# A change to a kernel

A Trainium2 kernel in Tile. Each change is traced through the code before it is run; then its result is given, and at the end why.

## The inputs

From the reference program:

~~~python
kernel_name = 'mk_macaron_d1_jaxref_r4_37a46c'
_drawn_inputs = setup_inputs
def setup_inputs(seed: int=0):
    np.random.seed(seed)
    _w = jnp.asarray
    def _L0_attn_setup():
        import jax, jax.numpy as jnp
        import numpy as np
        H = 16
        def _split_heads(t):
            B, N, D = t.shape
            return t.reshape(B, N, H, D // H).transpose(0, 2, 1, 3)
        key = jax.random.key(seed)
        ks = jax.random.split(key, 9)
        B, N, D = (4, 1024, 256)
        mk = lambda k, shape: jax.random.normal(k, shape, dtype=jnp.float32) * 0.02
        return {'x': jax.random.normal(ks[0], (B, N, D), dtype=jnp.float32), 'Wq': mk(ks[1], (D, D)), 'bq': mk(ks[2], (D,)), 'Wk': mk(ks[3], (D, D)), 'bk': mk(ks[4], (D,)), 'Wv': mk(ks[5], (D, D)), 'bv': mk(ks[6], (D,)), 'Wo': mk(ks[7], (D, D)), 'bo': mk(ks[8], (D,))}
    _L0_attn_in = _L0_attn_setup()
    def _L0_ffn_setup():
        import jax, jax.numpy as jnp
        import numpy as np
        E = 8
        K = 2
        CF = 1.25
        key = jax.random.key(seed)
        kx, kr, kg, ku, kd = jax.random.split(key, 5)
        D, F = (256, 1024)
        x = jax.random.normal(kx, (4, 512, D), dtype=jnp.float32)
        router_w = 0.02 * jax.random.normal(kr, (E, D), dtype=jnp.float32)
        wg = jax.random.normal(kg, (E, D, F), dtype=jnp.float32) / np.sqrt(D)
        wu = jax.random.normal(ku, (E, D, F), dtype=jnp.float32) / np.sqrt(D)
        wd = jax.random.normal(kd, (E, F, D), dtype=jnp.float32) / np.sqrt(F)
        return {'x': x, 'router_w': router_w, 'wg': wg, 'wu': wu, 'wd': wd}
    _L0_ffn_in = _L0_ffn_setup()
    _d = {'L0_attn_x': _L0_attn_in['x'], 'L0_attn_Wq': _L0_attn_in['Wq'], 'L0_attn_bq': _L0_attn_in['bq'], 'L0_attn_Wk': _L0_attn_in['Wk'], 'L0_attn_bk': _L0_attn_in['bk'], 'L0_attn_Wv': _L0_attn_in['Wv'], 'L0_attn_bv': _L0_attn_in['bv'], 'L0_attn_Wo': _L0_attn_in['Wo'], 'L0_attn_bo': _L0_attn_in['bo'], 'L0_ffn_router_w': _L0_ffn_in['router_w'], 'L0_ffn_wg': _L0_ffn_in['wg'], 'L0_ffn_wu': _L0_ffn_in['wu'], 'L0_ffn_wd': _L0_ffn_in['wd']}
    _x0 = _d['L0_attn_x']
    _d['L0_attn_x'] = jax.random.normal(jax.random.fold_in(jax.random.key(seed), 1), (4, 2048, 256), dtype=_x0.dtype)
    del _x0
    return _d
def setup_inputs(seed=0):
    import zlib
    import numpy as np
    out = dict(_drawn_inputs(seed))
    spreads = {}
    factors = {'L0_attn_Wq': 26.057,
     'L0_attn_bq': 200.0,
     'L0_attn_Wv': 8.0,
     'L0_attn_bv': 5.917,
     'L0_attn_Wo': 6.276}
    for name, (base, spread) in spreads.items():
        noise = np.random.default_rng([zlib.crc32(name.encode()), seed]).standard_normal(out[name].shape)
        drawn = base * np.exp(spread * noise) if base else spread * noise
        out[name] = jnp.asarray(drawn.astype(out[name].dtype))
    for name, factor in factors.items():
        out[name] = (out[name] * factor).astype(out[name].dtype)
    return out
~~~

## The kernel

This version passes the check below. Parts that the changes do not touch are left out, as marked.

~~~python
from contextlib import ExitStack
from itertools import chain
import concourse.bass as bass
import concourse.tile as tile
from concourse import mybir
from concourse.masks import make_identity
from concourse._compat import with_exitstack
F32 = mybir.dt.float32
F16 = mybir.dt.float16
I16 = mybir.dt.int16
I32 = mybir.dt.int32
AF = mybir.ActivationFunctionType
ALU = mybir.AluOpType
AX = mybir.AxisListType
PSUM = bass.MemoryType.PSUM
DRAM = bass.MemoryType.DRAM
P = 128
# ... lines 18 to 37 left out
):
    nc = tc.nc
    B, N, D = x_in.shape
    E, _, F = wg.shape
    NJ = N // P
    T = B * NJ
    DC = D // P
    FC = F // P
    CAP = max(1, int(1.25 * B * N / E))
    ST = CAP // P
# ... lines 48 to 50 left out
    const = ctx.enter_context(tc.tile_pool(name="const", bufs=1))
# ... lines 52 to 62 left out
    GT = T // (P // E)
    ident = const.tile([P, P], F32, name="ident")
    make_identity(nc, ident)
    ones = const.tile([P, P], F32, name="ones")
    nc.gpsimd.memset(ones, 1.0)
    row_of_ones = ones[:, :1].to_broadcast([P, GT * P])
    before = const.tile([P, P], F32, name="before")
    nc.gpsimd.affine_select(
        out=before, in_=ones, compare_op=ALU.is_gt, fill=0.0, base=0, pattern=[[1, P]], channel_multiplier=-1
    )
    heads = const.tile([P, P], F32, name="heads")
    nc.gpsimd.affine_select(
        out=heads, in_=ones, compare_op=ALU.is_ge, fill=0.0, base=0,
        pattern=[[-16, P // 16], [0, 16]], channel_multiplier=1,
    )
    nc.gpsimd.affine_select(
        out=heads, in_=heads, compare_op=ALU.is_ge, fill=0.0, base=15,
        pattern=[[16, P // 16], [0, 16]], channel_multiplier=-1,
    )
    rev = const.tile([P, E], F32, name="rev")
    nc.gpsimd.iota(rev, pattern=[[-1, E]], base=E, channel_multiplier=0, allow_small_or_imprecise_dtypes=True)
    count = const.tile([P, P], I16, name="count")
    nc.gpsimd.iota(count, pattern=[[1, P]], base=0, channel_multiplier=0)
    counts = const.tile([P, P, TG], I16, name="counts")
    nc.gpsimd.iota(counts, pattern=[[1, P], [0, TG]], base=0, channel_multiplier=0)
    from_below = const.tile([P, P + 1], F32, name="from_below")
    nc.gpsimd.iota(
        from_below, pattern=[[1, P + 1]], base=-1, channel_multiplier=0, allow_small_or_imprecise_dtypes=True
    )
    row_in = const.tile([P, 1], F32, name="row_in")
    nc.gpsimd.iota(row_in, pattern=[[0, 1]], base=0, channel_multiplier=1, allow_small_or_imprecise_dtypes=True)
    row_of = const.tile([P, T], F16, name="row_of")
    nc.gpsimd.iota(row_of, pattern=[[P, T]], base=0, channel_multiplier=0, allow_small_or_imprecise_dtypes=True)
    group = const.tile([P, P], F16, name="group")
    nc.gpsimd.tensor_copy(group, heads)
    ahead = const.tile([P, P], F16, name="ahead")
    nc.gpsimd.tensor_tensor(ahead, heads, before, ALU.mult)
    PAIR = 2
    SEG = P // PAIR
    half_of = const.tile([P, P], F16, name="half_of")
    nc.gpsimd.memset(half_of, 1.0)
    nc.gpsimd.affine_select(
        out=half_of, in_=half_of, compare_op=ALU.is_ge, fill=0.0, base=0,
        pattern=[[-SEG, PAIR], [0, SEG]], channel_multiplier=1,
    )
    nc.gpsimd.affine_select(
# ... lines 109 to 124 stand in the diff
    nc.gpsimd.memset(half_nowhere, (-1.0 - NOWHERE) / SEG)
    signs_short = const.tile([P, 1], F32, name="signs_short")
    nc.gpsimd.memset(signs_short, B * N - 2.0 * CAP + 1.0)
    minus_half = const.tile([P, 1], F32, name="minus_half")
    nc.gpsimd.memset(minus_half, -0.5)
    a_half = const.tile([P, 1], F32, name="a_half")
    nc.gpsimd.memset(a_half, 0.5)
    cap_part = const.tile([P, 1], F16, name="cap_part")
    nc.gpsimd.memset(cap_part, CAP * E / float(P))
    nowhere_part = const.tile([P, 1], F16, name="nowhere_part")
    nc.gpsimd.memset(nowhere_part, (-1.0 - NOWHERE) * E / P)
    minus_group = const.tile([P, P], F16, name="minus_group")
# ... lines 137 to 142 stand in the diff
    shift = const.tile([P, T], F32, name="shift")
    slot_lo = const.tile([P, E, T], I16, name="slot_lo")
    slot_hi = const.tile([P, E, T], I16, name="slot_hi")
    behind_lo = const.tile([P, E, T], F32, name="behind_lo")
    key2 = const.tile([P, GT * P], F32, name="key2")
    thr = const.tile([P, 1], F32, name="thr")
    found = const.tile([P, 1], F32, name="found")
    verdict = const.tile([P, 1], F32, name="verdict")
    scratch = const.tile([P, 2, GT * P], F16, name="scratch")
    signs = const.tile([P, 1], F16, name="signs")
# ... lines 153 to 160 left out
    def stay_busy(ps, n, cols=BANK):
        for _ in range(n):
            nc.tensor.matmul(ps[:, :cols], ident, row_of_ones[:, :cols], start=True, stop=True)
    def spread(ap, shape):
        return ap.to_broadcast(shape)
    def deviation(var, n, pool, dst, scale=1.0):
        ve = pool.tile([P, NJ], F32, tag="ve", name="ve", bufs=4)
        nc.gpsimd.tensor_scalar(ve[:, :n], var, scale, EPS, ALU.mult, ALU.add)
        nc.gpsimd.tensor_tensor(dst, ve[:, :n], spread(minus_half, [P, n]), ALU.pow)
    def norm_of(st, ts, pool):
        n = ts.stop - ts.start
        me, mo, ve, vo = (st[:, ts, k] for k in (1, 4, 2, 5))
# ... lines 173 to 175 left out
        nc.vector.tensor_tensor(d, me, mo, ALU.subtract)
# ... lines 177 to 179 left out
        deviation(v, n, pool, rstd[:, ts], 1.0 / D)
        nc.gpsimd.tensor_tensor(s, me, mo, ALU.add)
        nc.gpsimd.tensor_scalar(s, s, -0.5, None, ALU.mult)
        nc.gpsimd.tensor_tensor(shift[:, ts], s, rstd[:, ts], ALU.mult)
    def choose(xw, w, w0, ts, pool):
        n = ts.stop - ts.start
        full = [P, n, E]
        def new(name):
            return pool.tile([P, max(n, NJ), E], F32, tag=name, name=name, bufs=2 if n < T else 1)[:, :n, :]
        def small(name):
            return pool.tile([P, max(n, NJ)], F32, tag=name, name=name, bufs=2 if n < T else 1)[:, :n]
        def tt(o, a, b, op):
            nc.vector.tensor_tensor(o, a, b, op)
        def stt(o, a, c, b, op0, op1):
            nc.vector.scalar_tensor_tensor(o, a, c, b, op0, op1)
        def tok(a):
            return spread(a.unsqueeze(2), full)
        revs = spread(rev.unsqueeze(1), full)
        ex, tmp, p0, p1 = new("ex"), new("tmp"), new("p0"), new("p1")
        mx, rs, b1, sm = small("mx"), small("rs"), small("b1"), small("sm")
        tt(ex, xw[:, ts, D : D + E], tok(rstd[:, ts]), ALU.mult)
        yield
        nc.vector.tensor_reduce(mx, ex, AX.X, ALU.max)
        tt(ex, ex, tok(mx), ALU.subtract)
        nc.scalar.activation(ex, ex, AF.Exp)
        yield
        stt(tmp, ex, 1.0, revs, ALU.is_equal, ALU.mult)
        nc.vector.tensor_reduce(mx, tmp, AX.X, ALU.max)
        yield
        tt(p0, tmp, tok(mx), ALU.is_equal)
        nc.vector.tensor_reduce(sm, ex, AX.X, ALU.add)
        yield
        stt(ex, p0, -2.0, ex, ALU.mult, ALU.add)
        nc.vector.reciprocal(rs, sm)
        yield
        nc.vector.tensor_reduce(b1, ex, AX.X, ALU.max)
        tt(tmp, ex, tok(b1), ALU.is_equal)
        yield
        tt(tmp, tmp, revs, ALU.mult)
        tt(b1, b1, rs, ALU.mult)
        yield
        nc.vector.tensor_reduce(mx, tmp, AX.X, ALU.max)
        stt(sm, rs, 1e-6, b1, ALU.add, ALU.add)
        yield
        tt(p1, tmp, tok(mx), ALU.is_equal)
        nc.vector.reciprocal(sm, sm)
        yield
        tt(p1, p1, ex, ALU.mult)
        tt(rs, rs, sm, ALU.mult)
        yield
# ... lines 230 to 236 stand in the diff
            nc.scalar.activation(factor, by_token, AF.Sign)
            nc.scalar.mul(halves, by_token, 0.5)
        else:
            nc.gpsimd.tensor_scalar(halves, by_token, 0.5, None, ALU.mult)
            nc.gpsimd.tensor_scalar(factor, by_token, 0.0, None, ALU.is_gt)
        nc.gpsimd.tensor_tensor(by, factor, tok(shift[:, ts]), ALU.mult)
        nc.gpsimd.tensor_tensor(factor, factor, tok(rstd[:, ts]), ALU.mult)
    def write_rows(xw, to, ts):
        nc.sync.dma_start(out=tiles_of(to)[:, ts, :], in_=xw[:, ts, :])
    class Rest:
        def __init__(self, w, pool, ppool, tag):
            self.w, self.left = w, self.steps()
# ... lines 249 to 251 left out
        def step(self):
            next(self.left, None)
        def bank(self, name):
            return self.ppool.tile([P, BANK], F32, tag=self.tag, name=name, bufs=1)
        def search(self, key, unit, bits=15):
            nc.vector.memset(thr, unit * (0.5 - (1 << (bits - 1))))
            for n in range(bits):
                with nc.allow_low_precision(reason="sums of at most 512 signs are exact in half floats"):
                    nc.scalar.activation(
                        scratch[:, 0, :], key, AF.Sign, bias=thr, scale=1.0, accum_out=signs
                    )
                yield
                ps = self.bank("many")
                nc.tensor.matmul(ps[:, :1], group, signs, start=True, stop=True)
                nc.scalar.activation(verdict, ps[:, :1], AF.Sign, bias=signs_short, scale=1.0)
                last = n == bits - 1
                nc.scalar.activation(
                    thr, verdict, AF.Identity, bias=thr, scale=-unit * (0.5 if last else float(1 << (bits - 2 - n)))
                )
            nc.scalar.mul(found, thr, -1.0)
        def steps(self):
            ps = self.ppool.tile([P, GT, P], F32, tag="turn", name="turn", bufs=1)
            by_group = self.w.rearrange("p e (g r) -> p r (e g)", r=GT)
            for r in range(GT):
# ... lines 276 to 285 stand in the diff
            yield
            yield from self.search(key2, 1.0)
            yield
            tie, above = scratch[:, 0, :], scratch[:, 1, :]
            parts = self.pool.tile([P, 2], F16, name="parts")
            nc.vector.tensor_scalar(tie, key2, found, 0.0, ALU.is_equal, ALU.add, accum_out=parts[:, 1:2])
            nc.vector.tensor_scalar(above, key2, found, 0.0, ALU.is_gt, ALU.add, accum_out=parts[:, 0:1])
            yield
            cnt = self.bank("all")
            for k, sums in enumerate((
                ((group, cap_part), (minus_ahead, parts[:, 1:2]), (minus_group, parts[:, 0:1])),
                ((group, nowhere_part), (ahead, parts[:, 1:2]), (ahead, parts[:, 0:1])),
            )):
                for n, (a, b) in enumerate(sums):
                    nc.tensor.matmul(cnt[:, k : k + 1], a, b, start=(n == 0), stop=(n == 2))
            St = key2
            nc.vector.tensor_tensor_scan(St, row_of_ones, tie, 0.0, ALU.mult, ALU.add)
            nums = self.pool.tile([P, 2], F32, name="nums")
            need_t, off = (nums[:, k : k + 1] for k in range(2))
            nc.vector.tensor_copy(nums, cnt[:, :2])
            yield
            nc.vector.scalar_tensor_tensor(tie, St, need_t, tie, ALU.is_le, ALU.mult)
            nc.vector.tensor_tensor(above, above, tie, ALU.add)
            nc.vector.scalar_tensor_tensor(off, need_t, 0.0, off, ALU.min, ALU.add)
            yield
            nc.vector.tensor_tensor_scan(St, row_of_ones, above, 0.0, ALU.mult, ALU.add)
            nc.vector.scalar_tensor_tensor(St, St, off, above, ALU.add, ALU.mult)
            yield
            ps = self.bank("back").rearrange("p (r q) -> p r q", r=GT)
            for r in range(GT):
                nc.tensor.transpose(ps[:, r, :], St[:, r * P : (r + 1) * P], ident)
            slot = tie.bitcast(I16)
            nc.vector.tensor_scalar(
                slot.rearrange("p (q r) -> p q r", r=GT), ps.rearrange("p r q -> p q r"),
                float(NOWHERE), None, ALU.add,
            )
            rest = slice(PAIR * T, E * T)
            nc.vector.tensor_scalar(
                slot_hi.rearrange("p e t -> p (e t)")[:, rest], slot[:, rest], 7, None, ALU.logical_shift_right
            )
            nc.vector.tensor_scalar(
                slot_lo.rearrange("p e t -> p (e t)")[:, rest], slot[:, rest], P - 1, None, ALU.bitwise_and
            )
            nc.scalar.activation(behind_lo[:, PAIR:, :], slot_lo[:, PAIR:, :], AF.Identity, bias=a_half, scale=-1.0)
            yield
    def route(w0, rest, pool, ppool, beside=iter(())):
        def new(name, dtype=F16):
# ... lines 333 to 361 stand in the diff
        cnt = ppool.tile([P, 2], F32, tag="cnt", name="all", bufs=2)
        for k, sums in enumerate((
            ((half_of, half_cap), (minus_half_ahead, parts[:, 1:2]), (minus_half_of, parts[:, 0:1])),
            ((half_of, half_nowhere), (half_ahead, parts[:, 1:2]), (half_ahead, parts[:, 0:1])),
        )):
            for n, (a, b) in enumerate(sums):
                nc.tensor.matmul(cnt[:, k : k + 1], a, b, start=(n == 0), stop=(n == 2))
        place, nums = new("place", F32), one("nums", n=2)
        need_t, off = (nums[:, k : k + 1] for k in range(2))
        nc.vector.tensor_tensor_scan(place, row_of_ones[:, :P], tie, 0.0, ALU.mult, ALU.add)
        rest.step()
        nc.vector.tensor_copy(nums, cnt)
        nc.vector.scalar_tensor_tensor(tie, place, need_t, tie, ALU.is_le, ALU.mult)
        nc.vector.tensor_tensor(above, above, tie, ALU.add)
        nc.vector.scalar_tensor_tensor(off, need_t, 0.0, off, ALU.min, ALU.add)
        nc.vector.tensor_tensor_scan(place, row_of_ones[:, :P], above, 0.0, ALU.mult, ALU.add)
        nc.vector.scalar_tensor_tensor(place, place, off, above, ALU.add, ALU.mult)
        ps = ppool.tile([P, P], F32, tag="cnt", name="back", bufs=2)
        nc.tensor.transpose(ps, place, ident)
        slot = new("slot", I16)
        nc.vector.tensor_scalar(slot, ps, float(NOWHERE), None, ALU.add)
        first = slice(0, PAIR)
        nc.vector.tensor_scalar(
            slot_hi[:, first, :].rearrange("p e t -> p (e t)"), slot, 7, None, ALU.logical_shift_right
        )
        nc.vector.tensor_scalar(slot_lo[:, first, :].rearrange("p e t -> p (e t)"), slot, P - 1, None, ALU.bitwise_and)
        rest.step()
        nc.scalar.activation(behind_lo[:, first, :], slot_lo[:, first, :], AF.Identity, bias=a_half, scale=-1.0)
    class RowList:
        def __init__(self, e, pool, ppool, waited_for=False):
# ... lines 392 to 394 left out
        def high(self):
            hi = self.pool.tile([P, T * HI], F16, tag="hi", name="hi", bufs=1)
            hv = self.pool.tile([P, 2 * T * HI], F16, tag="hv", name="hv", bufs=1)
            at = slot_hi[:, self.e, :]
            if self.waited_for:
                shape = [P, HI, T // TG, TG]
                nc.vector.tensor_tensor(
                    hi.rearrange("p (i g t) -> p i g t", g=T // TG, t=TG),
                    spread(counts[:, :HI, :].unsqueeze(2), shape),
                    spread(at.rearrange("p (g t) -> p g t", t=TG).unsqueeze(1), shape), ALU.is_equal,
                )
                hv = hv.rearrange("p (k i t) -> p k i t", k=2, t=T)
                shape, hi = [P, HI, T], hi.rearrange("p (i t) -> p i t", t=T)
                nc.scalar.mul(hv[:, 0, :, :], hi, row_in)
                nc.vector.tensor_tensor(hv[:, 1, :, :], hi, spread(row_of.unsqueeze(1), shape), ALU.mult)
                self.hv = hv.rearrange("p k i t -> p t k i")
            else:
                shape, hi = [P, T, HI], hi.rearrange("p (t i) -> p t i", i=HI)
                nc.vector.tensor_tensor(
                    hi, spread(count[:, :HI].unsqueeze(1), shape), spread(at.unsqueeze(2), shape), ALU.is_equal
# ... lines 415 to 417 left out
                nc.vector.tensor_tensor(self.hv[:, :, 1, :], hi, spread(row_of.unsqueeze(2), shape), ALU.mult)
        def begin(self):
            self.ps = self.ppool.tile([P, BANK], F32, tag="one", name="ix", bufs=1)[:, : self.cols]
        def low(self, g):
            lo = self.pool.tile([P, TG * (P + 1)], F16, tag="lo", name="lo", bufs=8)
            if self.waited_for:
                at = slot_lo[:, self.e, g * TG : (g + 1) * TG]
                lo = lo[:, : TG * P].rearrange("p (s t) -> p s t", t=TG)
                nc.vector.tensor_tensor(lo, counts, spread(at.unsqueeze(1), [P, P, TG]), ALU.is_equal)
# ... lines 427 to 432 left out
        def products(self, g):
            lo = self.lo.pop(g)
            for t in range(g * TG, (g + 1) * TG):
                q = slice(t % Q * 32, t % Q * 32 + 32)
                nc.tensor.matmul(
                    self.ps[q, :], self.hv[:, t, :, :], lo[:, t % TG, :],
                    start=(t < Q), stop=(t >= T - Q),
                )
        def sum(self):
            self.sums = self.pool.tile([P, P], F32, tag="sums", name="sums", bufs=1)
            if self.waited_for:
                nc.scalar.copy(self.sums, self.ps)
            else:
                to = self.pool.tile([P, P + 1], F32, tag="to", name="to", bufs=1)
                nc.scalar.mul(to, self.ps, 0.5)
                nc.vector.tensor_tensor(self.sums, to[:, 1:], to[:, :P], ALU.subtract)
        def end(self):
            self.ps = self.ppool.tile([P, BANK], F32, tag="one", name="ixT", bufs=1)[:, :P]
            nc.tensor.transpose(self.ps, self.sums, ident)
            ixf = self.pool.tile([P, HI], F32, tag="ixf", name="ixf", bufs=2)
            nc.vector.tensor_reduce(ixf, self.ps.rearrange("p (g i) -> p i g", i=HI), AX.X, ALU.add)
            ix = self.pool.tile([P, HI], I32, tag="ixs", name="ixs", bufs=3)
# ... lines 455 to 471 left out
    def weight_sums(engine, e, wpool, weights, ws, *which):
        if e >= E:
            return
        for m in which:
# ... lines 476 to 479 left out
            for to, a, b, op in (
                (0, a21, a22, ALU.add), (1, o[:, m, 0, :], a11, ALU.subtract),
                (2, a11, a21, ALU.subtract), (3, a12, o[:, m, 1, :], ALU.subtract),
            ):
                engine.tensor_tensor(o[:, m, to, :], a, b, op)
                yield
    def experts(name, src, dst, wait_for, rest, weights, ws, wpool, lpool, pool, ppool):
        PER = ST // CH
        NL = T // TG
# ... lines 489 to 504 left out
        def norm(k, *tiles):
            for i in tiles:
                if k < len(chunks):
                    e, r = chunks[k][0], got[k][i]
                    row = r[:, 0:D]
                    by, of = (r[:, D + j * E + e : D + j * E + e + 1] for j in (1, 2))
                    if k == 0 and i % 2:
                        nc.vector.tensor_scalar(row, row, by, of, ALU.mult, ALU.add)
                    else:
                        nc.scalar.activation(row, row, AF.Identity, bias=of, scale=by)
        def turn(k, q):
# ... lines 516 to 520 left out
            ps = ppool.tile([P, BANK], F32, tag="tr", name="tr", bufs=1)
            for i in range(i0, i1):
                nc.tensor.transpose(
                    ps[:, (i - i0) * P : (i - i0 + 1) * P], got[k][i][:, c * P : (c + 1) * P], ident
                )
            nc.scalar.copy(turned[k][:, c, i0 * P : i1 * P], ps[:, : (i1 - i0) * P])
        def tt(o, a, b, op):
            nc.vector.tensor_tensor(o, a, b, op)
# ... lines 529 to 533 left out
        def sum_of_wd(k, j):
# ... lines 535 to 542 left out
            of = ((a21, a22, ALU.add), (o[:, 0], a11, ALU.subtract), (a11, a21, ALU.subtract),
                  (a12, o[:, 1], ALU.subtract))
            tt(o[:, j], *of[j])
        def sums_of_h(k, op, hq, hT):
            if k == len(chunks) - 1:
                return
            op(hT[:, 0, :], hq[:, 3, :], hq[:, 1, :], ALU.subtract)
            op(hq[:, 1, :], hq[:, 1, :], hq[:, 0, :], ALU.subtract)
            op(hT[:, 1, :], hq[:, 3, :], hq[:, 1, :], ALU.subtract)
            op(hT[:, 2, :], hq[:, 2, :], hT[:, 1, :], ALU.subtract)
        def sums_of_x(k):
# ... lines 554 to 558 left out
            tt(o[:, 0, :], b12, b11, ALU.subtract)
            tt(o[:, 1, :], b22, o[:, 0, :], ALU.subtract)
            tt(o[:, 2, :], b22, b12, ALU.subtract)
            tt(o[:, 3, :], b21, o[:, 1, :], ALU.subtract)
        def banks():
            return ppool.tile([P, 2, BANK], F32, tag="mm", name="mm", bufs=3)
        def units(k):
# ... lines 566 to 591 left out
            def finish(engine, p, qs=slice(0, 4)):
                engine.tensor_tensor(h(p)[:, qs, :], h(p)[:, qs, :], hT(p)[:, qs, :], ALU.mult)
            def first_product(p):
                ps = both(p, 0, 0, xT[:, 0, :BH])
                p1 = pool.tile([P, 2, BH], F32, tag="p1", name="p1", bufs=1)
                nc.scalar.copy(p1, ps)
                firsts[p] = ps, p1
            def sixth_product(p):
# ... lines 600 to 603 left out
                tt(u2s[p], firsts[p][1], ps, ALU.add)
            def second_product(p):
# ... lines 606 to 608 left out
                nc.scalar.copy(hT(p)[:, 0, :], c11[:, 1, :])
            first_product(0)
            if k == 0:
# ... lines 612 to 618 left out
                tt(block(0, 0), firsts[0][1], ps[:, :, :BH], ALU.add)
# ... lines 620 to 629 left out
            for p in range(NF):
                last = p == NF - 1
                u2, ps = u2s.pop(p), sixths.pop(p)
                for m in range(2):
                    product(p, m, ps[:, m, :], 2, None, x4[:, 2, :])
                tt(block(p, 3), u2, ps, ALU.add)
                early(k, p)
                tt(block(p, 2), block(p, 3), both(p, 1, 1, x4[:, 3, :]), ALU.add)
                if last:
                    silu(p, slice(2, 3))
                late(k, p)
                if k > 0:
                    aside(k)
                p5 = both(p, 0, None, x4[:, 0, :])
                tt(block(p, 3), block(p, 3), p5, ALU.add)
                if not last:
                    if p > 0:
                        finish(nc.vector, p - 1)
                        sums_of_h(k, gt, h(p - 1), hT(p - 1))
                    else:
                        sum_of_wd(k, 2)
                    first_product(p + 1)
                    sixth_product(p + 1)
                    aside(k)
                    tt(block(p, 1), u2, onto(p, p5, 3, None, xT[:, 1, BH:]), ALU.add)
                    silu(p, slice(0 if k == p == 0 else 1, 4))
                    second_product(p + 1)
                    if p == 0:
                        sum_of_wd(k, 3)
                    if p == NF - 2:
                        finish(nc.gpsimd, p)
                        sums_of_h(k, gt, h(p), hT(p))
                else:
                    tt(block(p, 1), u2, p5, ALU.add)
                    silu(p, slice(3, 4))
                    finish(nc.vector, p, slice(0, 4, 2))
                    next_list(k, lows=(3,))
                    tt(block(p, 1), block(p, 1), both(p, 3, None, xT[:, 1, BH:]), ALU.add)
                    silu(p, slice(1, 2))
                    finish(nc.vector, p, slice(1, 4, 2))
                    sums_of_h(k, tt, h(p), hT(p))
                hs.append((h(p), hT(p)))
            return hs
        following = [RowList(0, lpool, ppool, waited_for=True)]
        ys, more = {}, []
        def next_list(k, lows=(), products=()):
            e = chunks[k][0]
            if k % PER == 0 and e + 1 < E:
                if 0 in lows:
# ... lines 679 to 683 left out
                for g in lows:
                    following[0].low(g)
                return following[0]
        def aside(k):
            if k < PER:
                rest.step()
# ... lines 690 to 702 left out
        def send(k, *tiles):
# ... lines 704 to 706 left out
            ps = ppool.tile([P, BANK], F32, tag="tr", name="back", bufs=1)
            for n, i in enumerate(tiles):
                for j in range(DC):
                    nc.tensor.transpose(
                        ps[:, n * D + j * P : n * D + (j + 1) * P], y[:, j, i * P : (i + 1) * P], ident
                    )
            for n, i in enumerate(tiles):
# ... lines 714 to 716 left out
        def early(k, p):
# ... lines 718 to 724 left out
            if p < 3:
                next_list(k, lows=(p,))
# ... lines 727 to 731 left out
        def down(k, hs):
# ... lines 733 to 755 left out
            aside(k)
            next_list(k, lows=(4,))
# ... lines 758 to 761 left out
            elif e + 1 < E:
                following[0].high()
            turn(k + 1, 1)
            product(c11, block(0, 0), h(0), final)
            nc.scalar.copy(p1, c11)
            next_list(k, lows=(5,))
            product(two[:, 1], summed(2), hT(0), final)
            product(two[:, 0], summed(1), hT(1), final)
            aside(k)
            tt(u2, p1, two[:, 0], ALU.add)
            tt(u3, u2, two[:, 1], ALU.add)
            turn(k + 1, 3)
            product(c11, block(0, 1), h(2), more=True)
            nc.scalar.copy(own[:, 0, :], c11)
            next_list(k, lows=(6, 7))
# ... lines 777 to 781 left out
            tt(own[:, 3, :], u3, p5, ALU.add)
            sums_of_x(k + 1)
            aside(k)
            p4 = banks()[:, 0, :BH]
            product(p4, block(1, 1), hT(2))
            tt(own[:, 2, :], u3, p4, ALU.add)
            product(p5, summed(3), h(3), more=True)
            send(k, 0, 1)
            tt(own[:, 1, :], u2, p5, ALU.add)
# ... lines 791 to 794 left out
        def down_at_once(k, hs):
            e = chunks[k][0]
            order = [(i, p, j) for i in range(CH) for p in range(NF) for j in range(2)]
            order = sorted(order[: 4 * NF], key=lambda o: (o[1] == NF - 1, o[0])) + order[4 * NF :]
# ... lines 799 to 810 left out
        with tc.manual_schedule(engines=ENGINES - {mybir.EngineType.Pool}):
            rest.use(pool, ppool, "tr")
            first.high()
            rest.step()
            first.begin()
            for g in range(NL):
                first.low(g)
                first.products(g)
                if g in (2, 5):
                    rest.step()
            first.sum()
            lists[0] = first.end()
            rest.use(pool, ppool, "one")
            rest.step()
# ... lines 825 to 828 left out
            rest.step()
# ... lines 830 to 833 left out
            for k, (e, i0) in enumerate(chunks):
# ... lines 835 to 839 left out
    def attention_weights(pool, ppool):
# ... lines 841 to 852 left out
        yield
        nc.gpsimd.tensor_copy(wqx[:, :, D : D + E], wrx[:, :, :E])
        nc.gpsimd.memset(wqx[:, :, D + E :], -1.0 / D)
        for w in (wqx[:, :, 0:D], wvx):
            ps = ppool.tile([P, 2 * D], F32, tag="turn", name="means", bufs=1)
            for c in range(DC):
                nc.tensor.matmul(ps[:, :D], ones, w[:, c, :], start=(c == 0), stop=(c == DC - 1))
                yield
            mean = pool.tile([P, D], F32, tag="mean", name="mean", bufs=2)
            nc.scalar.mul(mean, ps[:, :D], 1.0 / D)
            nc.gpsimd.tensor_tensor(w, w, spread(mean.unsqueeze(1), [P, DC, D]), ALU.subtract)
            yield
        ps = ppool.tile([P, 2 * D], F32, tag="turn", name="woT", bufs=1)
        for c in range(DC):
            for k in range(DC):
                nc.tensor.transpose(
                    ps[:, c * D + k * P : c * D + (k + 1) * P], wox[:, k, c * P : (c + 1) * P], ident
                )
            yield
        woT = pool.tile([P, DC, D], F32, name="woT")
        nc.scalar.copy(woT, ps.rearrange("p (c e) -> p c e", c=DC))
        yield
        ps = ppool.tile([P, 2 * D], F32, tag="turn", name="wor", bufs=1)
# ... lines 876 to 884 left out
        ps = ppool.tile([P, 2 * D], F32, tag="turn", name="bor", bufs=1)
# ... lines 886 to 893 left out
    def attention(xw, w, w0, to, weights, pool, ppool):
# ... lines 895 to 915 left out
            ps = ppool.tile([P, 2, DC, P], F32, tag="tr", name="trx", bufs=2)
# ... lines 917 to 960 left out
            ps = ppool.tile([P, DC, 2, P], F32, tag="tr", name="trq", bufs=2)
# ... lines 962 to 987 left out
        def context_2(b):
            g = parts[b]
            ps = ppool.tile([P, DC, D], F32, tag="tr", name="trg", bufs=2)
            for c in range(DC):
                for k in range(DC):
                    nc.tensor.transpose(ps[:, c, k * P : (k + 1) * P], g[:, k, c * P : (c + 1) * P], ident)
            gT = pool.tile([P, DC, D], F32, tag="gT", name="gT", bufs=1)
            nc.scalar.copy(gT, ps)
            parts[b] = gT
        def context_3(b):
            gT = parts[b]
            ps = ppool.tile([P, DC, D], F32, tag="tr", name="ctx", bufs=2)
            cxT = pool.tile([P, DC, P], F32, tag="cxT", name="cxT", bufs=1)
            for k in range(DC):
                ks = slice(k * P, (k + 1) * P)
# ... lines 1003 to 1011 left out
        def context_4(b):
# ... lines 1013 to 1018 left out
            nc.vector.tensor_tensor(mo[b], ps[:, :, 0:W1], spread(box.unsqueeze(1), [P, DC, W1]), ALU.add)
        def add_y(i):
            tag = "qp" if i >= NP - PB and i % 2 else "py"
            ps = ppool.tile([P, 2, 2 * D], F32, tag=tag, name="py", bufs=1)
# ... lines 1023 to 1036 left out
        def square_y(i):
            for t in (2 * i, 2 * i + 1):
                square = pool.tile([P, D], F32, tag="square", name="square", bufs=2)
                x, less = xw[:, t, 0:D], xw[:, t, W1 - 1 : W1]
                if t < T - 1:
                    nc.scalar.activation(square, x, AF.Square, bias=less, accum_out=squares[:, t : t + 1])
                else:
                    nc.vector.scalar_tensor_tensor(
                        square, x, less, x, ALU.add, ALU.mult, accum_out=squares[:, t : t + 1]
                    )
            if i % 2:
                ts = slice(2 * i - 2, 2 * i + 2)
                deviation(squares[:, ts], 4, pool, rstd[:, ts], 1.0 / D)
                nc.gpsimd.tensor_tensor(shift[:, ts], xw[:, ts, W1 - 1], rstd[:, ts], ALU.mult)
            stop = 0
            for n in (NJ, NJ, NJ - 4, NJ - 4, 8):
                stop += n
                if 2 * i + 2 == stop:
                    ts = slice(stop - n, stop)
                    choosing.append((ts, choose(xw, w, w0, ts, pool)))
        def choose_on(n, which=0):
            while len(choosing) > which and n:
                ts, steps = choosing[which]
                n -= 1
                if next(steps, 0) == 0:
                    write_rows(xw, to, ts)
                    choosing.pop(which)
# ... lines 1064 to 1067 left out
            stay_busy(ppool.tile([P, 2, 2 * D], F32, tag="py", name="py", bufs=1)[:, 0, :], 7)
# ... lines 1069 to 1120 left out
    def first_router(xw, w, w0, pool, ppool, beside):
        NQ = T // 4
        st = pool.tile([P, T, 6], F32, name="st")
        xT, lT = {}, {}
        def turn(q):
            xT[q] = pool.tile([P, DC, 4 * P], F32, tag="xT", name="xT", bufs=3)
            for c in range(DC):
                ps = ppool.tile([P, 4 * P], F32, tag="tr", name="tr", bufs=3)
                for k in range(4):
                    nc.tensor.transpose(
                        ps[:, k * P : (k + 1) * P], xw[:, 4 * q + k, c * P : (c + 1) * P], ident
                    )
                nc.scalar.copy(xT[q][:, c, :], ps)
        def logits(q):
# ... lines 1135 to 1143 left out
            nc.scalar.copy(lT[q], ps)
        def back(q):
            ps = ppool.tile([P, P], F32, tag="lb", name="lb", bufs=1)
            nc.tensor.transpose(ps, lT.pop(q), ident)
            nc.scalar.copy(
# ... lines 1149 to 1152 left out
        for q in range(NQ + 2):
            if q < NQ:
# ... lines 1155 to 1157 left out
                if q + 1 in norms:
                    norm_of(st, slice(4 * norms[q + 1], 4 * q + 4), pool)
# ... lines 1160 to 1163 left out
        for _ in choose(xw, w, w0, slice(0, T), pool):
            next(beside, None)
        for _ in beside:
            pass
    ENGINES = {mybir.EngineType.PE, mybir.EngineType.DVE, mybir.EngineType.Activation, mybir.EngineType.Pool}
    with tc.tile_pool(name="w1", bufs=2) as wpool:
        weights, ws = {}, {}
        read = tc.alloc_tile_pool(name="read", bufs=1, side="right")
        with tc.tile_pool(name="r1", bufs=1) as pool, tc.tile_pool(name="r1p", bufs=2, space=PSUM) as ppool:
            xw = read.tile([P, T, W], F32, name="xw")
            w = read.tile([P, E, T], F32, name="w")
            for t in range(0, T, JL):
                nc.sync.dma_start(out=xw[:, t : t + JL, 0:D], in_=x_tiles[:, t : t + JL, :])
            wr = pool.tile([E, D], F32, name="wr")
            nc.scalar.dma_start(out=wr, in_=router_w)
# ... lines 1179 to 1185 stand in the diff
                ps = ppool.tile([P, DC, P], F32, tag="turn", name="wrT", bufs=1)
                for c in range(DC):
                    nc.tensor.transpose(ps[:, c, :E], wr[:, c * P : (c + 1) * P], ident[:E, :E])
                wrT = pool.tile([P, DC, E], F32, name="wrT")
                nc.vector.tensor_copy(wrT, ps[:, :, :E])
                ps = ppool.tile([P, DC, P], F32, tag="turn", name="means", bufs=1)
                for c in range(DC):
                    nc.tensor.matmul(ps[:, 0, :E], ones, wrT[:, c, :], start=(c == 0), stop=(c == DC - 1))
                mean = pool.tile([P, E], F32, name="wr_mean")
                nc.vector.tensor_scalar(mean, ps[:, 0, :E], 1.0 / D, None, ALU.mult)
                nc.vector.tensor_tensor(
                    wrx[:, :, :E], wrT, spread(mean.unsqueeze(1), [P, DC, E]), ALU.subtract
                )
                first_router(xw, w, w0, pool, ppool, steps)
                batches = [slice(b * NJ, (b + 1) * NJ) for b in range(B)]
                for n, b in enumerate(batches[:2] + batches + batches[2:]):
                    if 2 <= n < B + 2:
                        write_rows(xw, rows[0], b)
                    else:
                        nc.sync.dma_start(out=acc_tiles[:, b, :], in_=xw[:, b, 0:D])
                route(w0, rest, pool, ppool, weight_sums(nc.gpsimd, 0, wpool, weights, ws, 0, 1))
        with tc.tile_pool(name="l1", bufs=1) as lpool:
            read.release()
            with tc.tile_pool(name="f1", bufs=1) as pool, tc.tile_pool(name="f1p", bufs=2, space=PSUM) as ppool:
                experts("first", rows[0], acc, [], rest, weights, ws, wpool, lpool, pool, ppool)
    stored = []
# ... lines 1212 to 1218 stand in the diff
        attention(xw, w, w0, rows[1], att_weights, pool, ppool)
    with tc.tile_pool(name="w2", bufs=2) as wpool:
        weights, ws = {}, {}
        for e in range(2):
            load_expert(e, wpool, weights)
        with tc.tile_pool(name="r2", bufs=1) as pool, tc.tile_pool(name="r2p", bufs=2, space=PSUM) as ppool:
            with tc.manual_schedule(engines=ENGINES):
                rest = Rest(w, pool, ppool, "lg")
                route(w0, rest, pool, ppool, weight_sums(nc.gpsimd, 0, wpool, weights, ws, 0, 1))
        with tc.tile_pool(name="l2", bufs=1) as lpool:
            kept.release()
            with tc.tile_pool(name="f2", bufs=1) as pool, tc.tile_pool(name="f2p", bufs=2, space=PSUM) as ppool:
                experts("second", rows[1], out_rows, stored, rest, weights, ws, wpool, lpool, pool, ppool)
# ... lines 1232 to 1236 left out
def kernel(**inputs):
# ... lines 1238 to 1248 left out
    for i, (shape, dtype) in enumerate(_OUTS):
# ... lines 1250 to 1256 left out
~~~

## The check

Each version is built for the chip and then run in the instruction-level simulator with its race detector on. The run must end, and the outputs must be finite and agree with the reference within bounds. A version can fail by a data race, a semaphore race, a deadlock, NaN or inf, wrong values, a read of memory that it has not written, or a refusal by the build. The simulator fills memory that was never written with NaN and refuses most reads of bytes that still belong to an earlier tile. Tile gives a tile its slot at its first write; tiles of one tag take their slots in the order in which the code first writes them, while other ready work may be reordered; a deadlock over slots is found when the kernel is built.

## Change 1, to the kernel above

~~~diff
--- before.py
+++ after.py
@@ -109,16 +109,12 @@
         out=half_of, in_=half_of, compare_op=ALU.is_ge, fill=0.0, base=SEG - 1,
         pattern=[[SEG, PAIR], [0, SEG]], channel_multiplier=-1,
     )
-    half4 = const.tile([P, P], F16, name="half4")
-    nc.gpsimd.tensor_scalar(half4, half_of, 4.0, None, ALU.mult)
     minus_half_of = const.tile([P, P], F16, name="minus_half_of")
     nc.gpsimd.tensor_scalar(minus_half_of, half_of, -1.0, None, ALU.mult)
     half_ahead = const.tile([P, P], F16, name="half_ahead")
     nc.gpsimd.tensor_tensor(half_ahead, half_of, before, ALU.mult)
     minus_half_ahead = const.tile([P, P], F16, name="minus_half_ahead")
     nc.gpsimd.tensor_scalar(minus_half_ahead, half_ahead, -1.0, None, ALU.mult)
-    short = const.tile([P, 1], F16, name="short")
-    nc.gpsimd.memset(short, -(CAP - 1.0) / SEG)
     half_cap = const.tile([P, 1], F16, name="half_cap")
     nc.gpsimd.memset(half_cap, CAP / float(SEG))
     half_nowhere = const.tile([P, 1], F16, name="half_nowhere")
@@ -137,6 +133,46 @@
     nc.gpsimd.tensor_scalar(minus_group, heads, -1.0, None, ALU.mult)
     minus_ahead = const.tile([P, P], F16, name="minus_ahead")
     nc.gpsimd.tensor_scalar(minus_ahead, ahead, -1.0, None, ALU.mult)
+    COPIES = 4
+    MARKS = PAIR * COPIES
+    QT = T * MARKS // P
+    PARTS = ((1 << 16, 2.0**-7), (1, 2.0**-23))
+    ROUNDS = 7
+    own_mark = const.tile([P, MARKS + 1], F16, name="own_mark")
+    nc.gpsimd.memset(own_mark, 0.0)
+    nc.gpsimd.tensor_scalar(own_mark[:, :MARKS], heads[:, :: P // MARKS], float(P), None, ALU.mult)
+    less_cap = const.tile([P, MARKS + 1], F16, name="less_cap")
+    nc.gpsimd.memset(less_cap, 60000.0)
+    lack = -(CAP - 1.0) * P / SEG
+    nc.gpsimd.tensor_scalar(
+        less_cap[:, :MARKS], half_of[:, :: P // MARKS], 60000.0 + lack, -60000.0, ALU.mult, ALU.add
+    )
+    ranks = const.tile([P, COPIES], F32, name="ranks")
+    nc.gpsimd.iota(ranks, pattern=[[1, COPIES]], base=1, channel_multiplier=0, allow_small_or_imprecise_dtypes=True)
+    which = const.tile([P, 1], F32, name="which")
+    inside = const.tile([P, MARKS], F32, name="inside")
+    nc.vector.tensor_tensor(
+        inside.rearrange("p (e g) -> p e g", e=PAIR),
+        heads[:, :: P // MARKS].rearrange("p (e g) -> p e g", e=PAIR),
+        ranks.unsqueeze(1).to_broadcast([P, PAIR, COPIES]), ALU.mult,
+    )
+    nc.vector.tensor_reduce(which, inside, AX.X, ALU.add)
+    steps_of = const.tile([P, len(PARTS), ROUNDS, MARKS + 1], F32, name="steps_of")
+    moves = const.tile([P, len(PARTS), ROUNDS + 1], F32, name="moves")
+    for part, (base, unit) in enumerate(PARTS):
+        strides = [unit * (COPIES + 1) ** (ROUNDS - 1 - n) for n in range(ROUNDS)] + [0.0]
+        for n in range(ROUNDS):
+            nc.gpsimd.memset(steps_of[:, part, n, :], strides[n])
+            nc.gpsimd.memset(moves[:, part, n : n + 1], strides[n + 1] - strides[n])
+        nc.gpsimd.memset(moves[:, part, ROUNDS:], strides[0])
+    nc.gpsimd.tensor_tensor(
+        moves.rearrange("p a n -> p (a n)"), moves.rearrange("p a n -> p (a n)"),
+        which.to_broadcast([P, len(PARTS) * (ROUNDS + 1)]), ALU.mult,
+    )
+    for part, (base, unit) in enumerate(PARTS):
+        nc.gpsimd.tensor_scalar(
+            moves[:, part, ROUNDS:], moves[:, part, ROUNDS:], float(base), None, ALU.add
+        )
     wrx = const.tile([P, DC, 32], F32, name="wrx")
     mv = const.tile([P, T, 2], F32, name="mv")
     rstd = const.tile([P, T], F32, name="rstd")
@@ -230,7 +266,13 @@
         tt(p0, p0, p1, ALU.add)
         yield
         by_token = w[:, :, ts].rearrange("p e t -> p t e")
-        tt(w0[:, :, ts].rearrange("p e t -> p t e"), p0[:, :, :PAIR], spread(rs.unsqueeze(2), [P, n, PAIR]), ALU.mult)
+        in_part = [P, PAIR, COPIES, n // QT]
+        for r in range(QT):
+            tt(
+                w0[:, r].rearrange("p (e g q) -> p e g q", e=PAIR, g=COPIES)[:, :, :, ts.start // QT : ts.stop // QT],
+                spread(p0[:, r::QT, :PAIR].rearrange("p q e -> p e q").unsqueeze(2), in_part),
+                spread(rs[:, r::QT].unsqueeze(1).unsqueeze(1), in_part), ALU.mult,
+            )
         nc.gpsimd.tensor_tensor(by_token, p0, tok(rs), ALU.mult)
         halves, factor, by = (xw[:, ts, D + k * E : D + (k + 1) * E] for k in range(3))
         if n == T:
@@ -276,10 +318,9 @@
                 nc.tensor.transpose(ps[:, r, :], by_group[:, r, :], ident)
             bits = ps.rearrange("p r q -> p (r q)").bitcast(I32)
             yield
-            high = self.pool.tile([P, GT * P], I32, name="high15")
+            high, low = key2.bitcast(I32), scratch[:, 1, :].bitcast(I16)
             nc.vector.tensor_scalar(high, bits, ((1 << 15) - 1) << 15, None, ALU.bitwise_and)
-            low = self.pool.tile([P, GT * P], I32, name="low15")
-            nc.vector.tensor_scalar(low, bits, (1 << 15) - 1, None, ALU.bitwise_and)
+            nc.vector.tensor_scalar(low, bits.bitcast(I16)[:, ::2], (1 << 15) - 1, None, ALU.bitwise_and)
             yield from self.search(high, float(1 << 15))
             yield
             nc.vector.scalar_tensor_tensor(key2, high, found, low, ALU.subtract, ALU.add)
@@ -333,29 +374,48 @@
             return pool.tile([P, P], dtype, name=name)
         def one(name, dtype=F32, n=1):
             return pool.tile([P, n], dtype, name=name)
+        ps = ppool.tile([P, QT, P], F32, tag="tr", name="copies", bufs=3)
+        for r in range(QT):
+            nc.tensor.transpose(ps[:, r, :], w0[:, r], ident)
+        bits = ps.rearrange("p r q -> p (r q)").bitcast(I32)
+        ups, lows, marks = (
+            pool.tile([P, QT * P], d, name=n) for n, d in (("ups", F32), ("lows", F32), ("marks", F16))
+        )
+        nc.vector.tensor_scalar(
+            ups.bitcast(I32), bits, 15, 143 << 23, ALU.logical_shift_right, ALU.bitwise_or
+        )
         ps = ppool.tile([P, P], F32, tag="cnt", name="pair", bufs=2)
-        nc.tensor.transpose(ps, w0.rearrange("p e t -> p (e t)"), ident)
+        nc.tensor.transpose(ps, rest.w.rearrange("p e t -> p (e t)")[:, : PAIR * T], ident)
         wt = new("wt", F32)
-        nc.vector.tensor_copy(wt, ps)
-        cand, low, high = one("cand", I32), one("low", I32), one("high", I32)
+        nc.scalar.copy(wt, ps)
+        cand, top = one("cand", I32), one("top", I32)
         cand_f = cand.bitcast(F32)
-        part = one("part", F16)
+        part, seen = one("part", F16), one("seen", n=MARKS + 1)
         above, tie = new("above"), new("tie")
-        nc.vector.memset(cand, 1 << 29)
-        for bit in range(29, -1, -1):
-            reach = ppool.tile([P, 4], F32, tag="cnt", name="reach", bufs=2)
-            nc.tensor.matmul(reach[:, :1], half4, short, start=True, stop=False)
-            nc.vector.tensor_scalar(above, wt, cand_f, 0.0, ALU.is_ge, ALU.add, accum_out=part)
-            nc.tensor.matmul(reach[:, :1], half4, part, start=False, stop=True)
-            next(beside, None)
-            half = 1 << (bit - 1) if bit else 0
-            nc.vector.tensor_scalar(low, cand, (1 << bit) | half, None, ALU.bitwise_xor)
-            nc.vector.tensor_scalar(high, cand, half, None, ALU.bitwise_xor)
-            nc.vector.tensor_scalar(
-                cand_f, reach[:, :1], low.bitcast(F32), high.bitcast(F32), ALU.max, ALU.min
-            )
-            if bit % 2 == 0 or bit == 27:
-                rest.step()
+        mark = one("mark")
+        for half, key in enumerate((ups, lows)):
+            nc.vector.tensor_copy(mark, moves[:, half, ROUNDS:])
+            for n in range(ROUNDS):
+                reach = ppool.tile([P, MARKS + 1], F32, tag="cnt", name="reach", bufs=2)
+                nc.tensor.matmul(reach, half_of, less_cap, start=True, stop=False)
+                nc.vector.tensor_scalar(marks, key, mark, 0.0, ALU.is_ge, ALU.add, accum_out=part)
+                nc.tensor.matmul(reach, part.to_broadcast([P, P]), own_mark, start=False, stop=True)
+                next(beside, None)
+                rungs = steps_of[:, half, n, :]
+                nc.vector.tensor_tensor(rungs[:, MARKS:], mark, moves[:, half, n : n + 1], ALU.add)
+                if half == n == 0:
+                    nc.vector.tensor_scalar(
+                        lows.bitcast(I32), bits, (1 << 15) - 1, 127 << 23, ALU.bitwise_and, ALU.bitwise_or
+                    )
+                nc.vector.scalar_tensor_tensor(seen, reach, 0.0, rungs, ALU.max, ALU.min, accum_out=mark)
+                if n % 5 != 4 or half:
+                    rest.step()
+            if half == 0:
+                nc.vector.tensor_scalar(top, mark.bitcast(I32), 15, None, ALU.logical_shift_left)
+                nc.vector.scalar_tensor_tensor(lows, ups, mark, lows, ALU.subtract, ALU.add)
+        nc.vector.scalar_tensor_tensor(
+            cand, mark.bitcast(I32), (1 << 15) - 1, top, ALU.bitwise_and, ALU.bitwise_or
+        )
         parts = one("parts", F16, 2)
         nc.vector.tensor_scalar(tie, wt, cand_f, 0.0, ALU.is_equal, ALU.add, accum_out=parts[:, 1:2])
         nc.vector.tensor_scalar(above, wt, cand_f, 0.0, ALU.is_gt, ALU.add, accum_out=parts[:, 0:1])
@@ -1179,7 +1239,7 @@
             steps = attention_weights(pool, ppool)
             next(steps)
             load_expert(0, wpool, weights)
-            w0 = pool.tile([P, PAIR, T], F32, name="w0")
+            w0 = pool.tile([P, QT, P], F32, name="w0")
             rest = Rest(w, pool, ppool, "lg")
             with tc.manual_schedule(engines=ENGINES):
                 nc.gpsimd.memset(wrx, 0.0)
@@ -1212,7 +1272,7 @@
     kept = tc.alloc_tile_pool(name="kept", bufs=1, side="right")
     xw = kept.tile([P, T, W], F32, name="xw")
     w = kept.tile([P, E, T], F32, name="w")
-    w0 = kept.tile([P, PAIR, T], F32, name="w0")
+    w0 = kept.tile([P, QT, P], F32, name="w0")
     with tc.tile_pool(name="at", bufs=1) as pool, tc.tile_pool(name="atp", bufs=1, space=PSUM) as ppool:
         for t, n in [(0, 2), (2, 2)] + [(t, JL) for t in range(JL, T, JL)]:
             nc.sync.dma_start(out=xw[:, t : t + n, 0:D], in_=acc_tiles[:, t : t + n, :])
~~~

### Trace

1. Hunks in order.
   - (a) Drops `half4` and `short`.
   - (b) Adds const tiles `own_mark`, `less_cap`, `ranks`, `which`, `inside`, `steps_of`, `moves`.
   - (c) `choose` writes `w0` in layout [P, QT, (e g q)].
   - (d) `Rest.steps` puts `high` in `key2` and `low` in `scratch[:, 1, :]`.
   - (e) `route` replaces 30 one-bit rounds by 2 x 7 five-way rounds: PSUM tag "tr" for "copies", tag "cnt" for `reach` [P, 9], pool tiles `ups`, `lows`, `marks`, `seen`, `mark`, `top`, and fewer `rest.step()` calls.
   - (f) `w0` is allocated as [P, QT, P] in both places.

2. Constants. T=64, CAP=1280, SEG=64, MARKS=8, QT=4, GT=4. `heads[:, ::16]` is one-hot of p//16, so `own_mark` is 128 in the row's own column and 0 in column 8. `lack` = -1279*2 = -2558. `less_cap` is -2558 in the same half, -60000 in the other, and 60000 in column 8. Half floats hold all three exactly (steps 2 and 32 there). No remaining line uses `half4` or `short` among those printed.

3. Does `w0` get every column? `choose` slices are 0:64, or 0:16, 16:32, 32:44, 44:56, 56:64. All starts and sizes divide by 4. With start 32 and r=3, the source is tiles 35, 39, 43 and the target is q=8..10, where q*4+r gives 35, 39, 43. Destination and both sources have shape [P, 2, 4, n/4]. That is three free dims, the form `RowList.high` already gives to the same instruction. Every column of the 4x128 is written before `route`.

4. "copies" transposes. Row e*64+g*16+q receives 4 x 128 weights, so each (e, g) group of 16 rows holds all 8192 tokens. The tile is 2048 bytes, one bank. The first pool already has "tr" at bufs=3 with the same size. Visible second-pool tags are tr 3, cnt 2, lg 1, turn 1, which is seven banks. The four transposes accumulate nothing, so one bank is safe by the Trainium skill's PSUM page.

5. First round, half 0. `ups` = (bits>>15) | 143<<23, which reads as 65536 + hi/128. The strides are 5^6/128 = 122.07 down to 1/128, then 0. `which` is g+1, so `mark` starts at 65536 + (g+1)*122.07. `part` is at most 512, exact in F16. The first matmul gives -64*2558 = -163712 in own columns, and the second adds 128*count. So `reach` = 128*(count-1279).

6. Can `min` clip wrongly? A met mark gives at least 128, above the largest stride of 122.07. An unmet one is at most 0, and `max` makes it 0. Other-half columns are at most 1048576 - 3840000, hence 0. Column 8 is 3840000, above any `mark`, so it passes `mark + moves`. The existing `square` instruction shows `accum_out` summing an op1 that is not add. The sum is base + c*stride[n] + which*stride[n+1].

7. Middle and last trips. At n=3 the stride is 125/128. At n=6 it is 1/128 and the following one 0, so the `which` term vanishes and `mark` is the base in every row of its half. Seven rounds span 78124 units, above 32767. Values stay below 2^17 in multiples of 2^-7, thus exact in fp32.

8. Half 1. `lows` is 1 + lo*2^-23, then `ups - mark` is added. Equal highs keep exact lows. Lower highs fall below 1. Highs one above start at 65536 units, and fewer than CAP rows have them, so marks beyond 32767 are never met. `top` shifts the exponent out of 32 bits and leaves hi<<15. `cand` joins the 15 low bits. `top` is taken before `mark` is reset.

9. Does `reach` race or mix groups? The clearing matmul comes first, the accumulating one follows with `start=False`, and `next(beside, None)` and `rest.step()` stand after both, with Rest using another bank. The final DVE instruction has one PSUM input, `reach`. `bits` is last read at half == n == 0, after which no "tr" tile is requested in `route`.

10. Operand legality. `part.to_broadcast([P, P])` is a stationary operand of step 0; both matmuls are F16. `bits.bitcast(I16)[:, ::2]` reads PSUM at 2-byte elements, which the PSUM page allows; `low` lies in SBUF. The bitwise `scalar_tensor_tensor` with an integer immediate is a new form. The Trainium skill says a bitwise immediate is a raw pattern, but the builder's encoding in this call is not visible.

11. `wt` now comes from `rest.w`, written by Pool as `p0*rs`, while the threshold comes from DVE's product of the same fp32 operands. Both are a mask of 1 or 0 times... correction: `p0` also contains `p1` with `ex`, so it is a general product, rounded once on each engine. Both engines compute in fp32, so equality holds where roundings agree. The first columns `(e t)` of `rest.w` match `half_of`.

12. Rest's storage. Old route steps: 16 + 2 = 18, ending just after `key2` replaced the pool tiles. New: 6 + 7 + 2 = 15, stopping inside the first search, so `high` and `low` cross the pool change. Both now lie in const tiles. `search` writes only `scratch[:, 0, :]`. The update of `key2` from `high` is elementwise on the same 4 bytes. `above` overwrites `low` only afterwards. The "turn" bank is read in step 2, inside `route`.

13. Do enough steps remain? The generator yields 1+15+1+1+15+6 = 39 times, so `experts` must call 24 times before expert 2's list, against 21 before. Printed calls outside the chunks number five. `aside` runs while k < PER, and several bodies around it (lines 690-755, 777-781) are left out along with CH. If CH were 5 and NF 4, printed asides would be 6 and 10, totalling 21. Hidden calls decide whether three more exist. A shortage would leave `slot_hi` for later experts unwritten. The printed lines do not prove it.

14. Could a shifted step need the "one" bank while a list holds it? Each bank is taken, read and freed within one step, and nearly every step takes one before and after. The list's begin-to-end span for later experts is left out.

15. Space. Const grows about 450 bytes, `w0` by 1536, and route's pool swaps 4 KiB for about 5 KiB. No total can be formed.

16. Weighing. Arithmetic, layout and lifetimes close. The riskiest new access is `low` and `high` surviving the pool change, closed by `high, low = key2.bitcast(I32), scratch[:, 1, :].bitcast(I16)`. The open points are the step budget (an unwritten read), then the integer immediate. A pass is the forecast.

Verdict before the run: it passes the check (chance of passing: 71 in 100).

### Result

The version read memory that it had not written, or went out of bounds.

~~~text
RuntimeError: Attempt to read data for sbuf tensor behind_lo_172 (id: 44) accessed memory that's uninitialized
~~~

## Trying a fix

Step 13 found this: `route` now advances `Rest` 15 times, not 18, while the generator still yields 39 times. Its last piece alone writes `behind_lo[:, PAIR:, :]`, so `behind_lo_172` likely meets a later expert's list unwritten. The three calls belong in `route`'s rounds, restoring the hand-over point in both layers.

~~~diff
--- before.py
+++ after.py
@@ -409,5 +409,5 @@
                     )
                 nc.vector.scalar_tensor_tensor(seen, reach, 0.0, rungs, ALU.max, ALU.min, accum_out=mark)
-                if n % 5 != 4 or half:
+                for _ in range(2 if n == ROUNDS - 1 else 1):
                     rest.step()
             if half == 0:
~~~

Each half now gives 8 steps, hence 16, and the two later calls make 18, as before the change. `Rest` then leaves `route` with `key2` already combined, so the calls in `experts` reach the end where they used to. Two adjacent steps reuse one bank, but the first reads it before the second claims it. Space is unchanged. The remaining risk is wrong values or a race in the new rounds that the unwritten read hid. Chance of passing: 86 in 100.

The patched version passed the check.

The run confirms that too few `rest.step()` calls were the fault and that three more suffice; no chip ran the patched version. The lines that read `behind_lo` and part of the code in `experts` that may call `rest.step()` are left out, so the count rests on the printed calls, the message and this run. With 8+8+2 = 18 calls the patch cures it and adds no wait for a checker's sake. It gives up the change's lighter stepping: `half == 0`, `n == 4` steps again and each half's last round steps twice. More `aside` calls in `experts` before expert 2's list would be another place to mend.

## Why change 1 failed

The deciding rule is the message's: no read before a write. The `[:, PAIR:, :]` parts of `slot_hi`, `slot_lo` and `behind_lo` are written only by call 39. Before the change, 18 calls in `route` left 21 for `experts`, which sufficed. By the message and the printed calls, the write is not issued before that read, so a chip (not run) would build row lists from leftover bytes: harm, not a checker's objection.

The trace in hindsight. The counts of step 13 hold, but it left the point open with "Hidden calls decide whether three more exist". Step 16 went wrong: it forecast a pass, which assumed spare calls without evidence. With `CH` 5 and `NF` 4, neither of them printed, the printed supply equalled the old need exactly, while the change removed three calls and no hunk touched `aside`, the yields or `experts`. That should have outweighed the hope of slack.

Step 13 rightly said that `slot_hi` would be unwritten for the later experts, but it named no other tile. In the printed order `early` asks for `low` before `down` calls `high`, and the same missing stretch writes `behind_lo`, so that tile is likely met first.

Step 16 ranked the survival of `low` and `high` across the pool change as the riskiest access, though step 12 had closed it. The integer immediate of step 10 stands in the patched version too, which passed the simulator; a chip was not run.

To carry over. When a change shortens a loop that also advances a background generator by hand, count the yields up to its last write and the calls made before the first reader. If the old tally fits exactly and no hunk makes up the lost calls, treat the shortfall as a fault.
